# A change to a kernel

A Trainium2 kernel in raw Bass. Each change is traced through the code before it is run; then its result is given, and at the end why.

## The inputs

From the reference program:

~~~python
kernel_name = 'mk_xattn_ffn_d1_seqx_r2_58cb96'
~~~

The reference program's inputs, by name, type and shape:

~~~text
x: float32 [2, 2048, 512]
ctx_768: float32 [2, 77, 384]
L0_xattn_Wq: float32 [512, 512]
L0_xattn_bq: float32 [512]
L0_xattn_Wk: float32 [384, 512]
L0_xattn_bk: float32 [512]
L0_xattn_Wv: float32 [384, 512]
L0_xattn_bv: float32 [512]
L0_xattn_Wo: float32 [512, 512]
L0_xattn_bo: float32 [512]
L0_ffn_U1: float32 [512, 128]
L0_ffn_V1: float32 [128, 2048]
L0_ffn_b1: float32 [2048]
L0_ffn_U2: float32 [2048, 128]
L0_ffn_V2: float32 [128, 512]
L0_ffn_b2: float32 [512]
~~~

## The kernel

This version passes the check below. Parts that the changes do not touch are left out, as marked.

~~~python
import concourse.bass as bass
from concourse import mybir
from contextlib import ExitStack
F32 = mybir.dt.float32
F32R = mybir.dt.float32r
ALU = mybir.AluOpType
ACT = mybir.ActivationFunctionType
AX = mybir.AxisListType
P = 128
B, S, D = 2, 2048, 512
KV, CKV = 77, 384
H = 16
DH = D // H
GH = P // DH
G = H // GH
# ... lines 16 to 18 left out
KD = D // P
KC = CKV // P
R, FF = 128, 2048
NFF = FF // P
# ... lines 23 to 27 left out
TA = 256
NA = B * S // TA
TPB = S // P
TB = 512
UB = TB // P
NB = B * S // TB
def num(j, b, d=0):
    return 2 * j + (b + d)
def there(total, j, b, d):
    return not isinstance(j, int) or 0 <= 2 * j + b + d < total
def shift(j, b, d):
    return j + (b + d) // 2, (b + d) % 2
def is_block(n, j, b):
    return isinstance(j, int) and 2 * j + b == n
def until(eng, sem, value):
    if not isinstance(value, int) or value > 0:
        eng.wait_ge(sem, value)
# ... lines 45 to 47 left out
def xattn_ffn(nc, x, ctx_bias, wq, wk, wv, wo, bv, bo, u1, v1, u2, v2, b2, out):
# ... lines 49 to 54 left out
    with stack:
        def sb(name, shape, dt=F32):
            return stack.enter_context(nc.sbuf_tensor(name, shape, dt))
        def sem(name):
            return stack.enter_context(nc.semaphore(name))
# ... lines 60 to 62 left out
        v1_t = sb("v1_r", [P, 2 * FF], F32R)
        v1_r = v1_t[:, :].rearrange("p (h n) -> p h n", h=2)
# ... lines 65 to 70 left out
        q2t = sb("q2t_r", [P, 2, TB], F32R)
        ot = sb("ot_r", [P, 2, G, TA], F32R)
        u2_r = sb("u2_r", [P, 2, NFF, R], F32R)
        hs = sb("hs_r", [P, 4, 2, TB], F32R)
        z2t = wqo_r[:, 0:2 * KD * TB].rearrange("p (h k t) -> p h k t", h=2, k=KD)
        u1_r = zt_t[:, 0:2 * KD * R].rearrange("p (h k n) -> p h k n", h=2, k=KD)
        v2_r = zt_t[:, 2 * KD * R:2 * KD * R + 2 * D].rearrange("p (h n) -> p h n", h=2)
        xs = sb("xs", [P, 8 * D])
        xa = xs[:, 0:4 * D].rearrange("p (s d) -> p s d", s=4)
        xb = xs[:, 4 * D:].rearrange("p (s d) -> p s d", s=4)
# ... lines 81 to 84 left out
        fw = sb("fw", [P, 2 * FF + KD * R + D])
# ... lines 86 to 91 left out
        wv_f = fw[:, KC * D:2 * KC * D].rearrange("p (k n) -> p k n", k=KC)
        once = sb("once", [P, UB * D + 2 * G + NFF])
        ctxt_f = once[:, UB * D - KC * B * KV:UB * D].rearrange("p (k b w) -> p k b w", k=KC, b=B)
        v_f = once[0:KV, 0:B * D].rearrange("p (r b e d) -> p r b e d", r=2, b=B, e=2)
        z2 = once[:, 0:UB * D].rearrange("p (t d) -> p t d", t=UB)
        v1_f = fw[:, 0:FF]
# ... lines 98 to 105 stand in the diff
        bq_c, bk_c, b1_c = bias_c[:, 0:G], bias_c[:, G:2 * G], bias_c[:, 2 * G:]
        ident = sb("ident", [P, P])
        mhalf = sb("mhalf", [P, UB])
        eps_c = sb("eps_c", [P, UB])
# ... lines 110 to 117 left out
        ssum = sb("ssum", [P, 4, H])
        rsum = sb("rsum", [P, 4, H])
        bank = [stack.enter_context(nc.psum_tensor(f"bank{i}", [P, 512], F32)) for i in range(4, 8)]
# ... lines 121 to 127 stand in the diff
        in_xb = [sem(f"in_xb{i}") for i in range(4)]
        y_out = [sem(f"y_out{i}") for i in range(4)]
        in_wk, in_wv, in_wo, in_ctx = (sem(n) for n in ("in_wk", "in_wv", "in_wo", "in_ctx"))
        in_wq = [sem(f"in_wq{i}") for i in range(2)]
        in_bv, in_bo, in_b2 = (sem(n) for n in ("in_bv", "in_bo", "in_b2"))
        in_ffn, v_placed = sem("in_ffn"), sem("v_placed")
        const_ready, zeroed = sem("const_ready"), sem("zeroed")
        k_full, v_full, k_copied, v_copied = (sem(n) for n in ("k_full", "v_full", "k_copied", "v_copied"))
        wq_hi, wq_lo, wq_lo_pool, wo_hi, wo_lo = (
            sem(n) for n in ("wq_hi", "wq_lo", "wq_lo_pool", "wo_hi", "wo_lo"))
        stats_done, mv_done, var_done, rstd_done, z_done = (
            sem(n) for n in ("stats_done", "mv_done", "var_done", "rstd_done", "z_done"))
        zt_full, zt_hi, zt_lo, q_full, q_done = (
            sem(n) for n in ("zt_full", "zt_hi", "zt_lo", "q_full", "q_done"))
        s_full, s_clip, s_max, s_sub, s_exp, s_sum, s_rec, s_norm = (
            sem(n) for n in ("s_full", "s_clip", "s_max", "s_sub", "s_exp", "s_sum", "s_rec", "s_norm"))
# ... lines 144 to 151 stand in the diff
            sem(n) for n in ("stats2", "mv2", "var2", "rstd2", "z2_done", "yb_done"))
        z2t_full, z2t_hi, z2t_lo, p1_full, p1_hi, p1_lo = (
            sem(n) for n in ("z2t_full", "z2t_hi", "z2t_lo", "p1_full", "p1_hi", "p1_lo"))
        h_lo_last = sem("h_lo_last")
        h_full, h_gelu, h_hi, h_hi_odd, h_lo, h_lo_odd, u2_done, q2_hi, q2_lo, o2_full, o2_done = (
            sem(n) for n in ("h_full", "h_gelu", "h_hi", "h_hi_odd", "h_lo", "h_lo_odd", "u2_done", "q2_hi", "q2_lo",
                             "o2_full", "o2_done"))
        PASSES = ((0, 0), (0, 1), (1, 0))
# ... lines 160 to 168 stand in the diff
        def early(j, b, c):
            return is_block(0, j, b) and c < EARLY
        @block.sync
        def _(sp):
            def held(value):
                return value if isinstance(value, int) else sp.snap(value)
# ... lines 175 to 212 left out
            def load_ffn():
                sp.wait_ge(k_full, 1)
                sp.dma_start(v1_f, v1).then_inc(in_ffn, 16)
                sp.dma_start(u2_f, u2).then_inc(in_ffn, 16)
                sp.dma_start(u1_f, u1).then_inc(in_ffn, 16)
# ... lines 218 to 225 stand in the diff
                    if is_block(3, j, b):
# ... lines 227 to 242 stand in the diff
                            row = held(tile_row(j - 1, b, u))
                            sp.wait_ge(y_done, 2 * num(j, b, -2) + u + 1)
                            sp.dma_start(y_t[row, :, :], xb[:, k, :]).then_inc(y_out[k], 16)
                    if there(NA, j, b, 0) and not is_block(0, j, b):
                        load_xb(j, b)
            pairs(NA, body)
            for k in range(4):
# ... lines 250 to 256 stand in the diff
                        for t in range(UB):
                            row = UB * jj + (bb * TPB + t)
                            sp.wait_ge(o2_done, UB * num(j, b, -1) + t + 1)
                            sp.dma_start(out_t[row, :, :], y_of(jj, bb)[:, t, :])\
                              .then_inc(outs[bb], 16)
            for j in range(NB // 2 + 1):
                body2(j)
            for b in range(2):
                sp.wait_ge(outs[b], 16 * UB * (NB // 2))
        @block.gpsimd
        def _(pool):
# ... lines 268 to 316 left out
            def rstd2_of(j, b):
# ... lines 318 to 320 left out
                pool.tensor_tensor(var_b[:, :, 0], mv_b[:, :, 1], eps_c[:, :], ALU.add).then_inc(var2, 1)
                pool.wait_ge(var2, n + 1)
                pool.tensor_tensor(rstd_b[:, :, 0], var_b[:, :, 0], mhalf[:, :], ALU.pow).then_inc(rstd2, 1)
            def body(j):
                for b in range(2):
                    if is_block(0, j, b):
                        rstd_of(1, 0)
                    if is_block(1, j, b):
                        rstd_of(1, 1)
                    if there(NA, j, b, -1):
# ... lines 331 to 337 stand in the diff
                        x_plus_bo(*shift(j, b, -1), 1)
                    if there(NA, j, b, 0):
                        subtract_max(j, b, 1)
                        normalise(j, b, 0)
                    if there(NA, j, b, 3) and not is_block(0, j, b):
                        rstd_of(*shift(j, b, 3))
            pairs(NA, body)
            def y_plus_b2(j, b, t):
                if is_block(0, j, b) and t == 0:
                    pool.wait_ge(in_b2, 16)
                pool.wait_ge(z2_done, UB * (2 * j + b) + t + 1)
                y = y_of(j, b)[:, t, :]
                pool.tensor_tensor(y, y, bias_row[:, :], ALU.add).then_inc(yb_done, 1)
            rstd2_of(0, 1)
            def body2(j):
                for b in range(2):
                    for c in range(NFF):
                        if c % 2 and there(NB, j, b, 0) and not final(j, b, c):
                            pool.wait_ge(h_hi_odd, 8 * num(j, b) + c // 2 + 1)
                            pool.tensor_tensor(hs[:, c % 4, 1, :], hg[:, c % 4, :],
                                               hs[:, c % 4, 0, :].bitcast(F32), ALU.subtract)\
# ... lines 359 to 366 stand in the diff
        def _(act):
            def turned_z(j, b):
                n = 2 * j + b
                for u in range(2):
                    bk_ = z_bank(j, b, u)
                    act.wait_ge(zt_full, 2 * n + u + 1)
                    act.activation(zt[:, 0, :, u * P:(u + 1) * P],
                                   bk_[:, :].rearrange("p (k t) -> p k t", k=KD), ACT.Copy).then_inc(zt_hi, 1)
            def q_copy(j, b, half):
                n = 2 * j + b
                act.wait_ge(q_full, 2 * n + half + 1)
                for i in range(2):
                    g = 2 * half + i
                    last = act.activation(qt[:, b, g, :], B4[:, i * TA:(i + 1) * TA], ACT.Identity,
                                          bias=bq_c[:, g:g + 1])
                last.then_inc(q_done, 1)
# ... lines 383 to 393 left out
            def copy_probs(j, b, u, parts):
                s = 2 * (2 * j + b) + u
                for part in parts:
                    c0, bk_ = 4 * part, (B5, B6, B5)[part]
                    nch = min(4, NCH - c0)
                    act.wait_ge(pt_full, 3 * s + (part + 1))
                    act.activation(pt[:, c0:c0 + nch, u * P:(u + 1) * P],
                                   bk_[:, 0:nch * P].rearrange("p (c t) -> p c t", c=nch),
                                   ACT.Copy).then_inc(pt_copied, 1)
            def exponent(j, b, u):
                act.wait_ge(s_sub, 2 * num(j, b) + u + 1)
                act.activation(sc[:, u, :], sc[:, u, :], ACT.Exp).then_inc(s_exp, 1)
            def heads_high(j, b):
                n = 2 * j + b
                act.wait_ge(pv_full, n + 1)
# ... lines 409 to 418 stand in the diff
                               z2_bank(j, b, t).rearrange("p (k t) -> p k t", k=KD),
                               ACT.Copy).then_inc(z2t_hi, 1)
            def p1_high(j, b):
                act.wait_ge(p1_full, 2 * j + b + 1)
                act.activation(p1t[:, b, 0, :], p1_bank(j, b)[:, :], ACT.Copy).then_inc(p1_hi, 1)
            def first_tiles():
# ... lines 425 to 431 left out
                copy_probs(0, 0, 0, (2,))
                copy_probs(0, 0, 1, (0, 1))
                exponent(0, 1, 0)
                q_copy(1, 0, 1)
                copy_probs(0, 0, 1, (2,))
# ... lines 437 to 488 stand in the diff
                if is_block(0, j, b) and c == 0:
                    act.wait_ge(s_norm, 2 * NA)
                if not isinstance(j, int) or n >= 4:
                    if c % 2:
                        act.wait_ge(h_lo_odd, 8 * num(j, b) + (c + 1) // 2 - 2)
                    else:
# ... lines 495 to 500 stand in the diff
                act.activation(q2t[:, 0, :], (B4, B5)[b][:, :], ACT.Copy).then_inc(q2_hi, 1)
            def body2(j):
                for b in range(2):
                    for c in range(NFF):
                        if there(NB, j, b, 0):
# ... lines 506 to 508 left out
                            if c % 2:
                                if not isinstance(j, int) or n >= 4:
                                    act.wait_ge(u2_done, n - 3)
# ... lines 512 to 523 left out
        def _(dve):
# ... lines 525 to 541 left out
            def turned_z(j, b, us=(0, 1)):
                n = 2 * j + b
                for u in us:
                    bk_ = z_bank(j, b, u)
                    dve.wait_ge(zt_hi, 2 * n + u + 1)
                    dve.tensor_tensor(zt[:, 1, :, u * P:(u + 1) * P],
                                      bk_[:, :].rearrange("p (k t) -> p k t", k=KD),
                                      zt[:, 0, :, u * P:(u + 1) * P].bitcast(F32),
                                      ALU.subtract).then_inc(zt_lo, 1)
# ... lines 551 to 564 left out
            for g in range(G):
                src = ps_s[:, g // 3, (g % 3) * B * KV:(g % 3 + 1) * B * KV]
                last = dve.tensor_scalar(kt[:, g, :, :].rearrange("p b w -> p (b w)"), src,
# ... lines 568 to 574 left out
            def clip(j, b, u):
                s = 2 * (2 * j + b) + u
                dve.wait_ge(s_full, s + 1)
                until(dve, s_norm, s - 1)
                dve.tensor_scalar(sc[:, u, :].rearrange("p (g w) -> p g w", g=G), ps_s[:, :, 0:GW],
                                  CLAMP, -CLAMP, ALU.min, ALU.max).then_inc(s_clip, 1)
            def heads(u):
                return sc[:, u, :].rearrange("p (h w) -> p h w", h=H)
            def maxima(j, b, u):
                k, s = 2 * b + u, 2 * (2 * j + b) + u
                dve.wait_ge(s_clip, s + 1)
                dve.tensor_reduce(smax[:, k, :], heads(u), AX.X, ALU.max).then_inc(s_max, 1)
            def sums(j, b, u):
                k, s = 2 * b + u, 2 * (2 * j + b) + u
                dve.wait_ge(s_exp, s + 1)
                dve.tensor_reduce(ssum[:, k, :], heads(u), AX.X, ALU.add).then_inc(s_sum, 1)
                dve.wait_ge(s_sum, s + 1)
                dve.reciprocal(rsum[:, k, :], ssum[:, k, :]).then_inc(s_rec, 1)
            def heads_low(j, b):
                n = 2 * j + b
                for half, bk_ in ((0, B5), (1, B6)):
                    dve.wait_ge(ot_hi, 2 * n + half + 1)
                    dve.tensor_tensor(ot[:, 1, half::2, :],
                                      bk_[:, :].rearrange("p (e t) -> p e t", e=2),
                                      ot[:, 0, half::2, :].bitcast(F32),
                                      ALU.subtract).then_inc(ot_lo, 1)
            def y_sum(j, b, u):
# ... lines 602 to 613 stand in the diff
                dve.bn_stats(stats_b[:, t, :], y_of(j, b)[:, t, :]).then_inc(stats2, 1)
                dve.wait_ge(stats2, n + 1)
                dve.memset(stall[:, :], 0.0)
                dve.bn_aggr(mv_b[:, t, :], stats_b[:, t, :]).then_inc(mv2, 1)
            def norm_z2(j, b, t):
                n = 2 * j + b
                dve.wait_ge(rstd2, n + 1)
                until(dve, z2t_full, UB * (n - 1) + t + 1)
                dve.tensor_scalar(z2[:, t, :], y_of(j, b)[:, t, :], mv_b[:, t, 0:1], rstd_b[:, t, :],
                                  ALU.subtract, ALU.mult).then_inc(z2_done, 1)
            def turned_z2(j, b, t):
                dve.wait_ge(z2t_hi, UB * (2 * j + b) + t + 1)
                dve.tensor_tensor(z2t[:, 1, :, t * P:(t + 1) * P],
                                  z2_bank(j, b, t).rearrange("p (k t) -> p k t", k=KD),
                                  z2t[:, 0, :, t * P:(t + 1) * P].bitcast(F32),
                                  ALU.subtract).then_inc(z2t_lo, 1)
            def p1_low(j, b):
                dve.wait_ge(p1_hi, 2 * j + b + 1)
                dve.tensor_tensor(p1t[:, b, 1, :], p1_bank(j, b)[:, :], p1t[:, b, 0, :].bitcast(F32),
                                  ALU.subtract).then_inc(p1_lo, 1)
            def h_split(j, b, c):
# ... lines 635 to 642 left out
            def first_blocks():
# ... lines 644 to 661 left out
                maxima(0, 1, 1)
                sums(0, 1, 0)
                norm_stats(2, 0, 0)
                turned_z(1, 1)
                heads_low(0, 0)
# ... lines 667 to 730 stand in the diff
                dve.tensor_tensor(q2t[:, 1, :], (B4, B5)[b][:, :], q2t[:, 0, :].bitcast(F32),
                                  ALU.subtract).then_inc(q2_lo, 1)
            def out_sum(j, b, t):
                n = UB * (2 * j + b) + t
                dve.wait_ge(o2_full, n + 1)
                dve.wait_ge(yb_done, n + 1)
                y = y_of(j, b)[:, t, :]
                dve.tensor_tensor(y, o2_bank(j, b, t), y, ALU.add).then_inc(o2_done, 1)
# ... lines 739 to 766 left out
        def _(pe):
            def product(ps, lhs, rhs, first=True, last=True):
                for i, (a, c) in enumerate(PASSES):
                    mm = pe.matmul(ps, lhs(a), rhs(c), start=first and i == 0,
                                   stop=last and i == len(PASSES) - 1)
                return mm
            def turn_z(j, b, us=(0, 1)):
# ... lines 774 to 806 left out
            def scores(j, b, u):
# ... lines 808 to 810 left out
                for g in range(G):
                    for i in range(GH):
                        rows = slice(i * DH, (i + 1) * DH)
                        last = pe.matmul(ps_s[:, i, g * KV:(g + 1) * KV], qt[rows, b, g, u * P:(u + 1) * P],
                                         kt[rows, g, b, :])
                last.then_inc(s_full, 1)
            def turn_probs(j, b, u, parts):
                n = 2 * j + b
                s = 2 * n + u
                for part in parts:
# ... lines 821 to 836 left out
                    for c in range(4 * part, min(4 * part + 4, NCH)):
                        last = pe.transpose(bk_[:, (c % 4) * P:(c % 4 + 1) * P],
                                            sn[:, u, c * P:(c + 1) * P], ident[:, :])
                    last.then_inc(pt_full, 1)
            def weigh_values(j, b):
# ... lines 842 to 845 left out
                for e in range(2):
                    for part in range(2):
                        for i in range(GH):
                            c = 2 * GH + e if part else 2 * i + e
                            for r, bk_ in ((0, B5), (1, B6)):
                                rows = slice(r * HALF, (r + 1) * HALF)
                                last = pe.matmul(bk_[i * DH:(i + 1) * DH, e * TA:(e + 1) * TA],
                                                 vrows[rows, part, b, e, i, :], pt[rows, c, :],
                                                 start=part == 0, stop=part == 1)
                last.then_inc(pv_full, 1)
            def project_out(j, b, u):
# ... lines 857 to 873 stand in the diff
                    last = pe.transpose(z2_bank(j, b, t)[:, k * P:(k + 1) * P], z2[:, t, k * P:(k + 1) * P],
                                        ident[:, :])
                last.then_inc(z2t_full, 1)
            def project_u1(j, b):
                n = 2 * j + b
                pe.wait_ge(z2t_lo, UB * (n + 1))
                for k in range(KD):
                    last = product(p1_bank(j, b)[:, :], lambda a: u1_r[:, a, k, :], lambda a: z2t[:, a, k, :],
                                   k == 0, k == KD - 1)
                last.then_inc(p1_full, 1)
            def v_product(b):
                for k in range(KC):
                    last = pe.matmul((B5, B7)[b][0:KV, :], ctxt_f[:, k, b, :], wv_f[:, k, :],
# ... lines 887 to 894 left out
            def project_k(g):
                for k in range(KC):
                    last = pe.matmul(ps_s[:, g // 3, (g % 3) * B * KV:(g % 3 + 1) * B * KV],
# ... lines 898 to 903 left out
            for g in range(G):
                last = project_k(g)
# ... lines 906 to 912 left out
            def hidden(j, b, c):
                n = 2 * j + b
                if c == 0:
                    pe.wait_ge(p1_lo, n + 1)
                if not isinstance(j, int) or NFF * n + c >= 4:
                    pe.wait_ge(h_gelu, NFF * n + c - 3)
                product(ps_s[:, c % 4, :], lambda a: v1_r[:, a, c * P:(c + 1) * P],
                        lambda a: p1t[:, b, a, :]).then_inc(h_full, 1)
# ... lines 921 to 928 stand in the diff
                if c == 0:
                    until(pe, q2_lo, n - 1)
                product((B4, B5)[b][:, :], lambda a: u2_r[:, a, c, :], lambda a: hs[:, c % 4, a, :],
                        c == 0, c == NFF - 1).then_inc(u2_done, 1)
            def first_tiles():
# ... lines 934 to 948 left out
                turn_probs(0, 0, 1, (2,))
                turn_z(1, 1)
                pe.wait_ge(v_placed, 16 * (2 + 2 * GH))
                weigh_values(0, 0)
            def body(j):
# ... lines 954 to 973 stand in the diff
                                pe.wait_ge(zt_lo, 8)
                            project_out(j - 1, b, 0)
                        if u == 1 and after:
# ... lines 977 to 1017 stand in the diff
                        if there(NB, j, b, 0) and not early(j, b, c):
                            hidden(j, b, c)
                        if c >= 3 and there(NB, j, b, 0) and not (is_block(0, j, b) and c == 3):
                            project_u2(j, b, c - 3)
                        if c < 3 and there(NB, j, b, -1):
# ... lines 1023 to 1030 stand in the diff
                body2(j)
def layouts(inputs):
    import numpy as np
# ... lines 1034 to 1063 left out
~~~

## The check

Each version is built for the chip and then run in the instruction-level simulator with its race detector on. The run must end, and the outputs must be finite and agree with the reference within bounds. A version can fail by a data race, a semaphore race, a deadlock, NaN or inf, wrong values, a read of memory that it has not written, or a refusal by the build. The simulator fills memory that was never written with NaN and refuses most reads of bytes that still belong to an earlier tile.

## Change 1, to the kernel above

~~~diff
--- before.py
+++ after.py
@@ -98,8 +98,8 @@
         u2_f = fw[:, FF:2 * FF].rearrange("p (k n) -> p k n", k=NFF)
         u1_f = fw[:, 2 * FF:2 * FF + KD * R].rearrange("p (k n) -> p k n", k=KD)
         v2_f = fw[:, 2 * FF + KD * R:]
-        y_ring = [xa, fw[:, 0:UB * D].rearrange("p (t d) -> p t d", t=UB),
-                  fw[:, FF:FF + UB * D].rearrange("p (t d) -> p t d", t=UB), xb]
+        y_ring = [fw[:, 0:UB * D].rearrange("p (t d) -> p t d", t=UB),
+                  fw[:, FF:FF + UB * D].rearrange("p (t d) -> p t d", t=UB), xa, xb]
         y_of = lambda j, b: y_ring[(2 * j + b) % 4]
         bias_row = sb("bias_row", [P, D])
         bias_c = once[:, UB * D:]
@@ -121,7 +121,8 @@
         ps_s = stack.enter_context(nc.psum_tensor("ps_s", [P, 4, 512], F32))
         B4, B5, B6, B7 = bank
         z_bank = lambda j, b, u: B6 if u == 0 else B7 if is_block(2, j, b) or is_block(3, j, b) else B4
-        z2_bank = lambda j, b, t: (B4[:, :], ps_s[:, 0, :])[t % 2] if is_block(0, j, b) else B6[:, :]
+        z2_bank = lambda j, b, t: (B4, B7, B4, B4)[t][:, :] if is_block(0, j, b) else B6[:, :]
+        o_bank = lambda j, b, u: B6 if is_block(NA - 1, j, b) and u else B7
         o2_bank = lambda j, b, t: (B7[:, :], B6[:, :], ps_s[:, 0, :], ps_s[:, 1, :])[t if is_block(NB - 1, j, b) else 0]
         p1_bank = lambda j, b: B4 if is_block(0, j, b) else B6
         in_x = [sem(f"in_x{i}") for i in range(4)]
@@ -144,8 +145,8 @@
         pt_full, pt_copied, pv_full, ot_hi, ot_lo, o_full, xb_done, y_done = (
             sem(n) for n in ("pt_full", "pt_copied", "pv_full", "ot_hi", "ot_lo", "o_full",
                              "xb_done", "y_done"))
-        ffn_hi = [sem(f"ffn_hi_{n}") for n in ("u1", "v1", "v2", "u2")]
-        ffn_lo = [sem(f"ffn_lo_{n}") for n in ("u1", "v1", "v2", "u2")]
+        u1_hi, u1_lo, v2_hi, v2_lo = (sem(n) for n in ("u1_hi", "u1_lo", "v2_hi", "v2_lo"))
+        uv_hi, uv_lo = sem("uv_hi"), sem("uv_lo")
         in_y = [sem(f"in_y{i}") for i in range(2)]
         outs = [sem(f"outs{i}") for i in range(2)]
         stats2, mv2, var2, rstd2, z2_done, yb_done = (
@@ -160,9 +161,17 @@
         def tile_row(j, b, u):
             return 2 * j + (b * TPB + u)
         block = stack.enter_context(nc.Block())
+        NUV, UV0 = 8, 4
+        def uv_piece(i):
+            if i < 4:
+                cols = slice(i * NFF // 4, (i + 1) * NFF // 4)
+                return u2_r[:, 0, cols, :], u2_r[:, 1, cols, :], u2_f[:, cols, :]
+            cols = slice((i - 4) * FF // 4, (i - 3) * FF // 4)
+            return v1_r[:, 0, cols], v1_r[:, 1, cols], v1_f[:, cols]
         wq_half = lambda w, half: w[:, :, half * D // 2:(half + 1) * D // 2]
         TURNS, DOWNS = (4, 6, 8, 10), (5, 7, 9, 11)
         ADDS, STATS, NORMS = (1, 5, 9, 13), (5, 7, 9, 10), (12, 13, 14, 15)
+        LAST_ADDS = (1, 3, 5, 9)
         EARLY = 4
         def final(j, b, c):
             return is_block(NB - 1, j, b) and c == NFF - 1
@@ -218,8 +227,6 @@
                 sp.dma_start(v2_f, v2).then_inc(in_ffn, 16)
             def load_y(j, b):
                 until(sp, outs[b], 16 * UB * (j - 1))
-                if is_block(2, j, b):
-                    sp.wait_ge(ffn_lo[3], 1)
                 sp.dma_start(y_of(j, b), y_b[j + b * (S // TB), :, :, :]).then_inc(in_y[b], 16)
             def body(j):
                 for b in range(2):
@@ -227,16 +234,17 @@
                         load_ffn()
                     if there(NA, j, b, 3) and not (is_block(0, j, b) or is_block(1, j, b)):
                         load_x(*shift(j, b, 3))
+                    if is_block(UV0 + NUV, j, b):
+                        sp.wait_ge(uv_lo, NUV)
+                        for k in range(4):
+                            sp.wait_ge(y_out[k], 16 * (TB // TA))
+                        load_y(0, 0)
+                        load_y(0, 1)
                     if is_block(NA - 2, j, b):
                         for k in range(2):
-                            sp.wait_ge(y_out[k], 16 * (TB // TA))
+                            sp.wait_ge(y_out[k], 2 * 16 * (TB // TA))
                         sp.wait_ge(z_done, 2 * NA)
-                        load_y(0, 0)
-                    if is_block(NA, j, b):
-                        for k in range(2, 4):
-                            sp.wait_ge(y_out[k], 16 * (TB // TA))
-                        sp.wait_ge(ffn_lo[1], 1)
-                        load_y(0, 1)
+                        load_y(1, 0)
                     if there(NA, j, b, -2):
                         for u in range(2):
                             k = 2 * b + u
@@ -250,7 +258,7 @@
                 sp.wait_ge(y_out[k], 16 * (NA // 2))
             def body2(j):
                 for b in range(2):
-                    if there(NB, j, b, 2):
+                    if there(NB, j, b, 2) and not is_block(0, j, b):
                         load_y(j + 1, b)
                     if there(NB, j, b, -1):
                         jj, bb = shift(j, b, -1)
@@ -331,7 +339,7 @@
                         normalise(*shift(j, b, -1), 1)
                     if there(NA, j, b, 0):
                         subtract_max(j, b, 0)
-                    if is_block(NA - 1, j, b):
+                    if is_block(NA - 2, j, b):
                         rstd2_of(0, 0)
                     if there(NA, j, b, -1):
                         x_plus_bo(*shift(j, b, -1), 0)
@@ -359,8 +367,9 @@
                                 .then_inc(h_lo_odd, 1)
                         if c == 11 and there(NB, j, b, 2):
                             rstd2_of(j + 1, b)
-                        if c in ADDS and there(NB, j, b, 0):
-                            y_plus_b2(j, b, ADDS.index(c))
+                        adds = LAST_ADDS if is_block(NB - 1, j, b) else ADDS
+                        if c in adds and there(NB, j, b, 0):
+                            y_plus_b2(j, b, adds.index(c))
             for j in range(NB // 2 + 1):
                 body2(j)
         @block.scalar
@@ -409,10 +418,10 @@
                 for half, bk_ in ((0, B5), (1, B6)):
                     act.activation(ot[:, 0, half::2, :],
                                    bk_[:, :].rearrange("p (e t) -> p e t", e=2), ACT.Copy).then_inc(ot_hi, 1)
-            def ffn_high(i):
-                hi, src = ((u1_r[:, 0, :, :], u1_f), (v1_r[:, 0, :], v1_f), (v2_r[:, 0, :], v2_f),
-                           (u2_r[:, 0, :, :], u2_f))[i]
-                act.activation(hi, src, ACT.Copy).then_inc(ffn_hi[i], 1)
+            def uv_high(i):
+                hi, _, src = uv_piece(i)
+                act.wait_ge(in_ffn, 4 * 16)
+                act.activation(hi, src, ACT.Copy).then_inc(uv_hi, 1)
             def turned_z2(j, b, t):
                 act.wait_ge(z2t_full, UB * (2 * j + b) + t + 1)
                 act.activation(z2t[:, 0, :, t * P:(t + 1) * P],
@@ -437,52 +446,6 @@
                 turned_z(1, 1)
                 exponent(0, 1, 1)
                 heads_high(0, 0)
-            def body(j):
-                if j == 0:
-                    first_tiles()
-                    return
-                for b in range(2):
-                    before, after = there(NA, j, b, -1), there(NA, j, b, 1)
-                    for u in range(2):
-                        if u == 0 and after:
-                            q_copy(*shift(j, b, 1), 0)
-                        if before:
-                            copy_probs(*shift(j, b, -1), u, (0, 1))
-                        if is_block(NA, j, b) and u == 0:
-                            ffn_high(1)
-                            p1_high(0, 0)
-                        if u == 1 and after:
-                            q_copy(*shift(j, b, 1), 1)
-                        if before:
-                            copy_probs(*shift(j, b, -1), u, (2,))
-                        if u == 0 and there(NA, j, b, 0):
-                            exponent(j, b, 0)
-                    if there(NA, j, b, 2):
-                        turned_z(j + 1, b)
-                    if is_block(NA - 2, j, b):
-                        act.wait_ge(q_full, 2 * NA)
-                        act.wait_ge(in_ffn, 4 * 16)
-                        ffn_high(0)
-                        ffn_high(2)
-                        ffn_high(3)
-                    if is_block(NA - 1, j, b):
-                        turned_z2(0, 0, 0)
-                        turned_z2(0, 0, 1)
-                    if there(NA, j, b, 0):
-                        exponent(j, b, 1)
-                    if is_block(NA, j, b):
-                        gelu(0, 0, 0)
-                        gelu(0, 0, 1)
-                        act.wait_ge(xb_done, 2 * NA)
-                        act.dma_start(bias_row[:, :], b2.partition_broadcast(P)).then_inc(in_b2, 16)
-                    if before:
-                        heads_high(*shift(j, b, -1))
-                    if is_block(NA, j, b):
-                        gelu(0, 0, 2)
-                        gelu(0, 0, 3)
-                    if is_block(NA - 1, j, b):
-                        turned_z2(0, 0, 2)
-                        turned_z2(0, 0, 3)
             def gelu(j, b, c):
                 n = NFF * num(j, b) + c
                 act.wait_ge(h_full, n + 1)
@@ -495,6 +458,66 @@
                         act.wait_ge(h_lo, 8 * num(j, b) + c // 2 - 1)
                 act.activation(hg[:, c % 4, :], ps_s[:, c % 4, :], ACT.Gelu_apprx_tanh,
                                bias=b1_c[:, c:c + 1]).then_inc(h_gelu, 1)
+            def body(j):
+                if j == 0:
+                    first_tiles()
+                    return
+                if j == NA // 2 - 1:
+                    last_tiles()
+                if j >= NA // 2 - 1:
+                    return
+                for b in range(2):
+                    before, after = there(NA, j, b, -1), there(NA, j, b, 1)
+                    for u in range(2):
+                        if u == 0 and after:
+                            q_copy(*shift(j, b, 1), 0)
+                        if before:
+                            copy_probs(*shift(j, b, -1), u, (0, 1))
+                        if u == 1 and after:
+                            q_copy(*shift(j, b, 1), 1)
+                        if before:
+                            copy_probs(*shift(j, b, -1), u, (2,))
+                        if u == 0:
+                            exponent(j, b, 0)
+                    turned_z(j + 1, b)
+                    exponent(j, b, 1)
+                    if before:
+                        heads_high(*shift(j, b, -1))
+                    if 0 <= 2 * j + b - UV0 < NUV:
+                        uv_high(2 * j + b - UV0)
+            def last_tiles():
+                j = NA // 2 - 1
+                q_copy(j, 1, 0)
+                copy_probs(j - 1, 1, 0, (0, 1, 2))
+                exponent(j, 0, 0)
+                copy_probs(j - 1, 1, 1, (0, 1))
+                q_copy(j, 1, 1)
+                copy_probs(j - 1, 1, 1, (2,))
+                act.activation(u1_r[:, 0, :, :], u1_f, ACT.Copy).then_inc(u1_hi, 1)
+                act.activation(v2_r[:, 0, :], v2_f, ACT.Copy).then_inc(v2_hi, 1)
+                exponent(j, 0, 1)
+                heads_high(j - 1, 1)
+                turned_z2(0, 0, 0)
+                turned_z2(0, 0, 1)
+                copy_probs(j, 0, 0, (0, 1, 2))
+                exponent(j, 1, 0)
+                copy_probs(j, 0, 1, (0, 1))
+                turned_z2(0, 0, 2)
+                copy_probs(j, 0, 1, (2,))
+                turned_z2(0, 0, 3)
+                exponent(j, 1, 1)
+                heads_high(j, 0)
+                p1_high(0, 0)
+                copy_probs(j, 1, 0, (0, 1, 2))
+                gelu(0, 0, 0)
+                copy_probs(j, 1, 1, (0, 1))
+                gelu(0, 0, 1)
+                copy_probs(j, 1, 1, (2,))
+                act.wait_ge(xb_done, 2 * NA)
+                act.dma_start(bias_row[:, :], b2.partition_broadcast(P)).then_inc(in_b2, 16)
+                heads_high(j, 1)
+                gelu(0, 0, 2)
+                gelu(0, 0, 3)
             pairs(NA, body)
             def q2_high(j, b):
                 act.wait_ge(u2_done, NFF * (2 * j + b + 1))
@@ -602,12 +625,11 @@
                 k, s = 2 * b + u, 2 * (2 * j + b) + u
                 dve.wait_ge(o_full, s + 1)
                 dve.wait_ge(xb_done, s + 1)
-                dve.tensor_tensor(xb[:, k, :], B7[:, :], xb[:, k, :], ALU.add).then_inc(y_done, 1)
-            def ffn_low(i):
-                dve.wait_ge(ffn_hi[i], 1)
-                lo, src, hi = ((u1_r[:, 1, :, :], u1_f, u1_r[:, 0, :, :]), (v1_r[:, 1, :], v1_f, v1_r[:, 0, :]),
-                               (v2_r[:, 1, :], v2_f, v2_r[:, 0, :]), (u2_r[:, 1, :, :], u2_f, u2_r[:, 0, :, :]))[i]
-                dve.tensor_tensor(lo, src, hi.bitcast(F32), ALU.subtract).then_inc(ffn_lo[i], 1)
+                dve.tensor_tensor(xb[:, k, :], o_bank(j, b, u)[:, :], xb[:, k, :], ALU.add).then_inc(y_done, 1)
+            def uv_low(i):
+                hi, lo, src = uv_piece(i)
+                dve.wait_ge(uv_hi, i + 1)
+                dve.tensor_tensor(lo, src, hi.bitcast(F32), ALU.subtract).then_inc(uv_lo, 1)
             def norm_stats2(j, b, t):
                 n = UB * (2 * j + b) + t
                 dve.wait_ge(in_y[b], 16 * (j + 1))
@@ -667,64 +689,79 @@
                 sums(0, 1, 1)
                 norm_stats(2, 0, 1)
             def body(j):
-                if isinstance(j, int) and j == 0:
+                if j == 0:
                     first_blocks()
                     return
+                if j == NA // 2 - 1:
+                    last_tiles()
+                if j >= NA // 2 - 1:
+                    return
                 for b in range(2):
-                    here, before = there(NA, j, b, 0), there(NA, j, b, -1)
                     for u in range(2):
-                        if here:
-                            clip(j, b, u)
-                            maxima(j, b, u)
-                        if u == 0 and is_block(NA - 1, j, b):
-                            norm_stats2(0, 0, 2)
-                            norm_stats2(0, 0, 3)
-                            ffn_low(0)
-                        if u == 1 and is_block(NA - 1, j, b):
-                            for t in range(UB):
-                                norm_z2(0, 0, t)
-                        if u == 1 and here:
+                        clip(j, b, u)
+                        maxima(j, b, u)
+                        if u == 1:
                             sums(j, b, 0)
-                        if u == 0 and there(NA, j, b, 2):
+                        if u == 0:
                             norm_z(j + 1, b)
-                        if is_block(NA, j, b) and u == 0:
-                            ffn_low(1)
-                            p1_low(0, 0)
-                            ffn_low(2)
-                        if u == 0 and there(NA, j, b, -2):
+                        if u == 0 and 0 <= 2 * j + b - UV0 < NUV:
+                            uv_low(2 * j + b - UV0)
+                        if u == 0:
                             y_sum(j - 1, b, 0)
-                        if is_block(NA, j, b) and u == 0:
-                            ffn_low(3)
-                        if is_block(NA + 1, j, b) and u == 0:
-                            h_split(0, 0, 2)
-                        if is_block(NA - 2, j, b):
-                            norm_stats2(0, 0, u)
                         if there(NA, j, b, 3):
                             norm_stats(*shift(j, b, 3), u)
-                    if there(NA, j, b, 2):
-                        turned_z(j + 1, b, (0,))
-                    if there(NA, j, b, -2):
-                        y_sum(j - 1, b, 1)
-                    if there(NA, j, b, 2):
-                        turned_z(j + 1, b, (1,))
-                    if is_block(NA - 1, j, b):
-                        turned_z2(0, 0, 0)
-                        turned_z2(0, 0, 1)
-                    if here and not is_block(NA - 1, j, b):
-                        sums(j, b, 1)
-                    if is_block(NA, j, b):
-                        norm_stats2(0, 1, 0)
-                        norm_stats2(0, 1, 1)
-                    if before:
-                        heads_low(*shift(j, b, -1))
-                    if is_block(NA - 1, j, b):
-                        turned_z2(0, 0, 2)
-                        turned_z2(0, 0, 3)
-                        sums(j, b, 1)
-                    if is_block(NA, j, b):
-                        norm_stats2(0, 1, 2)
-                        norm_stats2(0, 1, 3)
-                        h_split(0, 0, 0)
+                        else:
+                            norm_stats2(0, 0, u)
+                    turned_z(j + 1, b, (0,))
+                    y_sum(j - 1, b, 1)
+                    turned_z(j + 1, b, (1,))
+                    sums(j, b, 1)
+                    heads_low(*shift(j, b, -1))
+            def last_tiles():
+                j = NA // 2 - 1
+                clip(j, 0, 0)
+                maxima(j, 0, 0)
+                norm_stats2(0, 0, 2)
+                norm_stats2(0, 0, 3)
+                y_sum(j - 1, 0, 0)
+                clip(j, 0, 1)
+                maxima(j, 0, 1)
+                sums(j, 0, 0)
+                for t in range(UB):
+                    norm_z2(0, 0, t)
+                y_sum(j - 1, 0, 1)
+                dve.wait_ge(u1_hi, 1)
+                dve.tensor_tensor(u1_r[:, 1, :, :], u1_f, u1_r[:, 0, :, :].bitcast(F32),
+                                  ALU.subtract).then_inc(u1_lo, 1)
+                sums(j, 0, 1)
+                heads_low(j - 1, 1)
+                clip(j, 1, 0)
+                maxima(j, 1, 0)
+                turned_z2(0, 0, 0)
+                turned_z2(0, 0, 1)
+                y_sum(j - 1, 1, 0)
+                clip(j, 1, 1)
+                maxima(j, 1, 1)
+                sums(j, 1, 0)
+                turned_z2(0, 0, 2)
+                y_sum(j - 1, 1, 1)
+                turned_z2(0, 0, 3)
+                sums(j, 1, 1)
+                heads_low(j, 0)
+                p1_low(0, 0)
+                dve.wait_ge(v2_hi, 1)
+                dve.tensor_tensor(v2_r[:, 1, :], v2_f, v2_r[:, 0, :].bitcast(F32), ALU.subtract).then_inc(v2_lo, 1)
+                norm_stats2(0, 1, 0)
+                y_sum(j, 0, 0)
+                norm_stats2(0, 1, 1)
+                norm_stats2(0, 1, 2)
+                h_split(0, 0, 0)
+                norm_stats2(0, 1, 3)
+                y_sum(j, 0, 1)
+                heads_low(j, 1)
+                h_split(0, 0, 2)
+                y_sum(j, 1, 0)
+                y_sum(j, 1, 1)
             pairs(NA, body)
             def q2_low(j, b):
                 dve.wait_ge(q2_hi, 2 * j + b + 1)
@@ -857,17 +894,26 @@
                 n = 2 * j + b
                 pe.wait_ge(ot_lo, 2 * n + 2)
                 until(pe, y_done, 2 * n + u)
+                if is_block(NA - 3, j, b) and u == 0:
+                    pe.wait_ge(z2t_lo, 2)
                 for k in range(KD):
-                    last = product(B7[:, :], lambda a: ot[:, a, k, u * P:(u + 1) * P],
+                    last = product(o_bank(j, b, u)[:, :], lambda a: ot[:, a, k, u * P:(u + 1) * P],
                                    lambda a: wo_r[:, a, k, :], k == 0, k == KD - 1)
                 last.then_inc(o_full, 1)
             def turn_z2(j, b, t):
                 n = 2 * j + b
                 pe.wait_ge(z2_done, UB * n + t + 1)
                 if is_block(0, j, b):
-                    until(pe, z2t_lo, t - 1)
+                    if t == 0:
+                        pe.wait_ge(q_done, 2 * NA)
+                    elif t == 1:
+                        pe.wait_ge(y_done, 2 * (NA - 3))
+                    else:
+                        pe.wait_ge(z2t_lo, 2 * t - 3)
                 elif t == 0:
                     until(pe, p1_lo, n)
+                    if is_block(1, j, b):
+                        pe.wait_ge(y_done, 2 * NA)
                 else:
                     pe.wait_ge(z2t_lo, UB * n + t)
                 for k in range(KD):
@@ -921,8 +967,14 @@
             def project_u2(j, b, c):
                 n = 2 * j + b
                 if final(j, b, c):
+                    pe.wait_ge(h_hi_odd, 8 * NB)
+                    for a in range(2):
+                        pe.matmul((B4, B5)[b][:, :], u2_r[:, a, c, :], hs[:, c % 4, 0, :], start=False, stop=False)
                     pe.wait_ge(h_lo_last, 1)
-                elif c % 2:
+                    pe.matmul((B4, B5)[b][:, :], u2_r[:, 0, c, :], hs[:, c % 4, 1, :], start=False, stop=True)\
+                      .then_inc(u2_done, 1)
+                    return
+                if c % 2:
                     pe.wait_ge(h_lo_odd, 8 * n + (c + 1) // 2)
                 else:
                     pe.wait_ge(h_lo, 8 * n + c // 2 + 1)
@@ -954,20 +1006,18 @@
                 if j == 0:
                     first_tiles()
                     return
+                if j == NA // 2 - 1:
+                    last_tiles()
+                if j >= NA // 2 - 1:
+                    return
                 for b in range(2):
-                    here, before, after = there(NA, j, b, 0), there(NA, j, b, -1), there(NA, j, b, 1)
+                    before, after = there(NA, j, b, -1), there(NA, j, b, 1)
                     for u in range(2):
-                        if here:
-                            scores(j, b, u)
+                        scores(j, b, u)
                         if u == 0 and after:
                             project_q(*shift(j, b, 1), 0)
                         if before:
                             turn_probs(*shift(j, b, -1), u, (0, 1))
-                        if is_block(NA, j, b) and u == 0:
-                            pe.wait_ge(ffn_lo[0], 1)
-                            project_u1(0, 0)
-                        if is_block(NA, j, b) and u == 1:
-                            hidden(0, 0, 1)
                         if u == 0 and there(NA, j, b, -2):
                             if is_block(2, j, b):
                                 pe.wait_ge(wo_lo, 1)
@@ -977,41 +1027,77 @@
                             project_q(*shift(j, b, 1), 1)
                         if before:
                             turn_probs(*shift(j, b, -1), u, (2,))
-                        if is_block(NA, j, b) and u == 0:
-                            pe.wait_ge(ffn_lo[1], 1)
-                            hidden(0, 0, 0)
-                        if is_block(NA + 1, j, b) and u == 0:
-                            pe.wait_ge(ffn_lo[3], 1)
-                            project_u2(0, 0, 0)
-                    if there(NA, j, b, 2):
-                        turn_z(j + 1, b, (0,))
+                    turn_z(j + 1, b, (0,))
                     if there(NA, j, b, -2):
                         project_out(j - 1, b, 1)
-                    if there(NA, j, b, 2):
-                        turn_z(j + 1, b, (1,))
-                    if is_block(NA - 1, j, b):
-                        pe.wait_ge(s_clip, 2 * NA)
-                        turn_z2(0, 0, 0)
-                        turn_z2(0, 0, 1)
+                    turn_z(j + 1, b, (1,))
                     if before:
                         weigh_values(*shift(j, b, -1))
-                    if is_block(NA - 1, j, b):
-                        turn_z2(0, 0, 2)
-                        turn_z2(0, 0, 3)
-                    if is_block(NA, j, b):
-                        hidden(0, 0, 2)
-                        hidden(0, 0, 3)
+            def last_tiles():
+                j = NA // 2 - 1
+                scores(j, 0, 0)
+                project_q(j, 1, 0)
+                turn_probs(j - 1, 1, 0, (0, 1))
+                project_out(j - 1, 0, 0)
+                turn_probs(j - 1, 1, 0, (2,))
+                scores(j, 0, 1)
+                turn_probs(j - 1, 1, 1, (0, 1))
+                project_q(j, 1, 1)
+                turn_probs(j - 1, 1, 1, (2,))
+                project_out(j - 1, 0, 1)
+                weigh_values(j - 1, 1)
+                scores(j, 1, 0)
+                turn_z2(0, 0, 0)
+                turn_z2(0, 0, 1)
+                turn_probs(j, 0, 0, (0, 1))
+                project_out(j - 1, 1, 0)
+                turn_probs(j, 0, 0, (2,))
+                scores(j, 1, 1)
+                turn_probs(j, 0, 1, (0, 1))
+                turn_z2(0, 0, 2)
+                turn_probs(j, 0, 1, (2,))
+                project_out(j - 1, 1, 1)
+                turn_z2(0, 0, 3)
+                weigh_values(j, 0)
+                pe.wait_ge(u1_lo, 1)
+                project_u1(0, 0)
+                turn_probs(j, 1, 0, (0, 1))
+                project_out(j, 0, 0)
+                turn_probs(j, 1, 0, (2,))
+                pe.wait_ge(uv_lo, NUV)
+                pe.wait_ge(s_clip, 2 * NA)
+                hidden(0, 0, 0)
+                turn_probs(j, 1, 1, (0, 1))
+                hidden(0, 0, 1)
+                turn_probs(j, 1, 1, (2,))
+                project_out(j, 0, 1)
+                weigh_values(j, 1)
+                hidden(0, 0, 2)
+                hidden(0, 0, 3)
+                project_u2(0, 0, 0)
+                project_out(j, 1, 0)
+                project_out(j, 1, 1)
             pairs(NA, body)
             def project_v2(j, b, t):
                 n = 2 * j + b
                 pe.wait_ge(q2_lo, n + 1)
                 if is_block(0, j, b) and t == 0:
-                    pe.wait_ge(ffn_lo[2], 1)
+                    pe.wait_ge(v2_lo, 1)
                     pe.wait_ge(y_done, 2 * NA)
-                if not is_block(NB - 1, j, b) or t == 0:
-                    until(pe, o2_done, UB * n + t)
+                until(pe, o2_done, UB * n + t)
                 product(o2_bank(j, b, t), lambda a: q2t[:, a, t * P:(t + 1) * P],
                         lambda a: v2_r[:, a, :]).then_inc(o2_full, 1)
+            def project_last_v2(j, b):
+                pe.wait_ge(q2_hi, NB)
+                pe.wait_ge(o2_done, UB * (NB - 1))
+                for t in range(UB):
+                    for i in range(2):
+                        pe.matmul(o2_bank(j, b, t), q2t[:, 0, t * P:(t + 1) * P], v2_r[:, i, :],
+                                  start=i == 0, stop=False)
+                pe.wait_ge(q2_lo, NB)
+                for t in range(UB):
+                    pe.matmul(o2_bank(j, b, t), q2t[:, 1, t * P:(t + 1) * P], v2_r[:, 0, :],
+                              start=False, stop=True).then_inc(o2_full, 1)
             def body2(j):
                 for b in range(2):
                     for c in range(NFF):
@@ -1023,8 +1109,10 @@
                             project_u2(*shift(j, b, -1), NFF + c - 3)
                         if c in TURNS and there(NB, j, b, 1):
                             turn_z2(*shift(j, b, 1), TURNS.index(c))
-                        if c in DOWNS and there(NB, j, b, -1):
+                        if c in DOWNS and there(NB, j, b, -1) and not is_block(NB, j, b):
                             project_v2(*shift(j, b, -1), DOWNS.index(c))
+                        if is_block(NB, j, b) and c == 3:
+                            project_last_v2(*shift(j, b, -1))
                         if c == 12 and there(NB, j, b, 1):
                             project_u1(*shift(j, b, 1))
             for j in range(NB // 2 + 1):
~~~

### Trace

1. Hunks in the diff's order.
 - `y_ring` is rotated: slot 0 is `fw[0:2048]`, slot 1 is `fw[2048:4096]`, slot 2 is `xa`, slot 3 is `xb`.
 - `z2_bank` for block 0 becomes B4, B7, B4, B4. A new `o_bank` gives B6 for (NA-1, u=1) and B7 otherwise.
 - Semaphore lists `ffn_hi/lo` are replaced by `u1_hi/lo`, `v2_hi/lo`, `uv_hi`, `uv_lo`.
 - `NUV, UV0 = 8, 4`, `uv_piece` and `LAST_ADDS` are added.
 - sync: the `load_y` wait on `ffn_lo[3]` goes. `load_y(0,0)` and `load_y(0,1)` move to block 12, and `load_y(1,0)` goes to block 14.
 - gpsimd: `rstd2_of(0,0)` moves to block NA-2, and the last block uses `LAST_ADDS`.
 - scalar: `uv_high` is added. `body` now runs j = 1..6 and `last_tiles` covers the rest.
 - vector: `uv_low` is added, `y_sum` reads `o_bank`, and `body`/`last_tiles` are split the same way.
 - tensor: `last_tiles`, new waits in `project_out` and `turn_z2`, a split final `project_u2`, and `project_last_v2`.

2. Constants. NA = 2·2048/256 = 16, NB = 8, UB = 4, FF = 2048, NFF = 16. `pairs` is in left-out lines. The passing scalar and tensor bodies already compare `j == 0`, and the printed calls use j from 0 to 8, so j is taken as a Python int.

3. `uv_piece` shapes. For i in 0..3, `cols` is 4 of the 16 u2 chunks, so hi, lo and source are [128, 4, 128]. For i in 4..7, `cols` is 512 of the 2048 v1 columns. The eight pieces cover u2 and v1 once each. The sources are fp32 SBUF, the high part is F32R from ScalarE, and the low part is a VectorE subtract of two SBUF inputs over 128 partitions. These forms match the removed `ffn_high` and `ffn_low`, and both inputs start at partition 0, so the operands are legal.

4. Who writes the source of a piece? `uv_high` has `act.wait_ge(in_ffn, 4 * 16)`. `load_ffn` issues v1, u2, u1 and v2, each adding 16, so 64 means that all four have landed. The load is issued at block 3, and the first piece falls at block UV0 = 4. `uv_low` waits on `uv_hi`, which follows that load. The read is covered.

5. Can the scalar and vector queues meet at the pieces? The scalar body for (j, b), j = 1..6, runs in this order: q_copy and copy_probs for u = 0, `exponent(j, b, 0)`, q_copy and copy_probs for u = 1, `turned_z(j + 1, b)`, `exponent(j, b, 1)`, `heads_high` of the previous block, then `uv_high(2 * j + b - UV0)`. The vector body for the same (j, b) runs: u = 0: `clip`, `maxima`, `norm_z(j + 1, b)`, `uv_low(2 * j + b - UV0)`, `y_sum(j - 1, b, 0)`, `norm_stats`; then u = 1: `clip`, `maxima`, and the rest. Both use the same piece index in the same block.

6. First trip, j = 2, b = 0, n = 4, piece 0.
 - VectorE after `norm_z(3, 0)` meets `dve.wait_ge(uv_hi, i + 1)`, that is `uv_hi >= 1`.
 - `uv_hi` is incremented only in `uv_high`: `act.activation(hi, src, ACT.Copy).then_inc(uv_hi, 1)`. The condition `0 <= 2 * j + b - UV0 < NUV` first holds at this block, so no earlier call exists. The old `first_tiles` text cannot call it, because the name is new and the diff adds no call there.
 - ScalarE reaches `uv_high(0)` only after `exponent(2, 0, 1)`, whose wait is `act.wait_ge(s_sub, 2 * num(j, b) + u + 1)` = `s_sub >= 10`.
 - The tenth `s_sub` comes from GpSimd's `subtract_max(2, 0, 1)`. Its body is left out, but it subtracts the row maxima that `maxima` writes to `smax[:, k, :]` with `.then_inc(s_max, 1)`.
 - VectorE's `maxima` calls so far number 4 in pair 0, 4 in pair 1 and one for (2, 0, 0): nine. The tenth, `maxima(2, 0, 1)`, stands after `uv_low(0)` in VectorE's stream, as does `clip(2, 0, 1)`.

7. Could a queue step past its wait? The Trainium skill's PSUM page states that the ScalarE, VectorE and GpSimdE queues are strict FIFO. VectorE's later `clip` and `maxima` therefore cannot overtake `uv_low(0)`, and ScalarE's `uv_high(0)` cannot overtake `exponent(2, 0, 1)`.

8. Could `s_sub` reach 10 without `maxima(2, 0, 1)`? The `exponent` wait numbers one `s_sub` per tile, with tile 2n+u needing count 2n+u+1. A subtract for tile 9 that did not wait for that tile's maximum would use stale data in the passing kernel. The score buffer `sc[:, 1, :]` for that tile is also first written by `clip(2, 0, 1)`, equally behind `uv_low(0)`. So the loop is VectorE `uv_low(0)` → `uv_hi` → ScalarE `uv_high(0)` → `s_sub` 10 → GpSimd → `s_max` 10 → VectorE. It closes on every schedule.

9. Was this order safe before? The removed `ffn_low(0)` ran at NA-1, u = 0, while `ffn_high(0)` ran at NA-2, in the preceding block. That is a distance of one block, and the new indices give a distance of zero with the producer at the block's end.

10. sync at block 12: `sp.wait_ge(uv_lo, NUV)` needs eight pieces, whose last call is at VectorE's (5, 1). It would be reachable if pieces flowed, but it hangs as a consequence. `y_out[k] >= 32` covers pairs 0 and 1, which is what block (0, b)'s 512 rows per batch need. `y_out >= 64` for k = 0, 1 covers pairs 2 and 3 for `load_y(1, 0)`. The `z_done >= 2 * NA` wait protects `xa`. The counts agree.

11. `o_bank`: only tile (15, u=1) uses B6. `weigh_values(7, 1)` precedes it on TensorE, and `project_out` waits `ot_lo >= 2 * n + 2`, so `heads_low(7, 1)` has read B6. `turn_z2` for block 1 waits `y_done >= 2 * NA` before writing B6.

12. `turn_z2(0, 0, 1)` writes B7 after `y_done >= 26`. The last earlier B7 results are tiles 24 and 25, from `project_out(6, 0, ·)`, so the count fits. `project_out(6, 1, 0)` then waits `z2t_lo >= 2`, so B7 is read first.

13. Final `project_u2` and `project_last_v2` keep the three products (hi·hi, lo·hi, hi·lo), with start only on the first matmul of each bank. Those banks differ per t (B7, B6, `ps_s` 0 and 1). No earlier failure appears there, and none of it is reached before block 4.

14. Weighing. The certain fault is the cycle at block 4 between VectorE's wait on `uv_hi >= 1` and ScalarE's wait on `s_sub >= 10`. Operand forms and shapes printed for the build are legal, and every other changed access, the later pieces apart, comes at block 12 or later. The forecast is a deadlock.

Verdict before the run: it deadlocks (chance of passing: 4 in 100).

### Result

The version deadlocked.

~~~text
DeadlockException: Deadlock detected!
simulate(): machine quiescent with 43 timeline(s) still parked — deadlock:
  core 0 I-1076: parked on SemWait { wait: SyncWait { sync_type: semaphore, id: 139, ant_name: Some("zt_full"), wait_mode: sem_ge_imm, wait_value: Some(14), wait_reg: None }, receive_overhead_ns: 8 }
  core 0 I-126: parked on SemWait { wait: SyncWait { sync_type: semaphore, id: 159, ant_name: Some("y_done"), wait_mode: sem_ge_imm, wait_value: Some(5), wait_reg: None }, receive_overhead_ns: 0 }
  core 0 I-2341: parked on SemWait { wait: SyncWait { sync_type: semaphore, id: 164, ant_name: Some("uv_hi"), wait_mode: sem_ge_imm, wait_value: Some(1), wait_reg: None }, receive_overhead_ns: 7 }
[cut]
~~~

## Why change 1 failed

Another version passed the same check. Against the failing version:

~~~diff
--- before.py
+++ after.py
@@ -704,8 +704,8 @@
                             sums(j, b, 0)
                         if u == 0:
                             norm_z(j + 1, b)
-                        if u == 0 and 0 <= 2 * j + b - UV0 < NUV:
-                            uv_low(2 * j + b - UV0)
+                        if u == 0 and 0 <= 2 * j + b - UV0 - 1 < NUV:
+                            uv_low(2 * j + b - UV0 - 1)
                         if u == 0:
                             y_sum(j - 1, b, 0)
                         if there(NA, j, b, 3):
~~~

The message prints three of the 43 parked timelines, and their waits fit one loop: `uv_hi` >= 1 can only be VectorE's `uv_low(0)`, and in the printed code only ScalarE's `turned_z` waits on `zt_full`. In block 4 (j = 2, b = 0) VectorE meets `uv_low(2 * j + b - UV0)`, piece 0, and waits `uv_hi` >= 1 ahead of `y_sum(j - 1, b, 0)`.

ScalarE issues `uv_high` last in the same block. Before it stands `turned_z(j + 1, b)`, n = 6, whose u = 1 wait is 2·6+1+1 = 14 on `zt_full`, as printed.

By its numbering (the body of `turn_z` is left out) that fourteenth count comes from TensorE's `turn_z(j + 1, b, (1,))`, behind `project_out(j - 1, b, 1)`, which waits `until(pe, y_done, 2 * n + u)` = 2·2+1 = 5. The fifth `y_done` is the `y_sum(1, 0, 0)` held behind `uv_low(0)`. The printed `y_done` 5 may be this wait or sync's store wait, 2·2+0+1 = 5; both need that increment.

The repair moves VectorE's `uv_low` of piece i to block i + 5 and leaves `uv_high` at block i + 4, so VectorE finishes block 4 before waiting for piece 0: a cure. The deciding rule is in-order issue per engine, the Trainium skill's strict FIFO for ScalarE and VectorE; TensorE's matmuls likewise stay in program order. The cycle is in the program's waits, so a chip would hang too (not run).

The trace in hindsight. Steps 5 and 6 decided it: same piece, same block, with VectorE's consumer ahead of work that ScalarE's producer needs. Step 14 is false in naming "ScalarE's wait on `s_sub` >= 10" as the closing wait: ScalarE stopped earlier, at `zt_full` >= 14, and the loop runs through `project_out` and `y_done` 5. The `s_sub` loop of steps 6 to 8 stands behind that, and rests on the left-out body of `subtract_max`. Step 9's one-block distance is what the repair restores. The pass shows no fault at the later places that steps 10 to 13 cleared.

To carry over. When a producer and consumer pair on two in-order engines is moved into a software-pipelined loop, check whether anything ahead of the producer in its queue needs work standing behind the consumer in the same block; if so, move the consumer behind that work, as here a block later, or the producer ahead of what needs it.
